# Reordered stages of the routed-expert tile pipeline on the tensor, scalar and vector engines

A Trainium2 kernel in raw Bass, reviewed for correctness before it was run.

## The reference

~~~python
import numpy as np
import jax
import jax.numpy as jnp
def _softmax(x, axis=-1):
    return jax.nn.softmax(x, axis=axis)
def _gelu(x):
    return jax.nn.gelu(x, approximate=True)
def _silu(x):
    return jax.nn.silu(x)
def _sigmoid(x):
    return jax.nn.sigmoid(x)
def _layernorm(x, axis=-1, eps=1e-05):
    m = jnp.mean(x, axis=axis, keepdims=True)
    v = jnp.var(x, axis=axis, keepdims=True)
    return (x - m) / jnp.sqrt(v + eps)
def _scatter_add(tgt, idx, src, axis=0):
    return tgt.at[idx].add(src)
def _segment_sum(src, seg, n):
    return jax.ops.segment_sum(src, seg, n)
kernel_name = 'mk_flamingo_gated_d1_seqx_r8_08fc00'
def setup_inputs(seed: int=0):
    np.random.seed(seed)
    _w = jnp.asarray
    def _rec_inputs():
        import jax
        import jax.numpy as jnp
        _rk = jax.random.key(seed)
        x = 7.22e-05 + 1 * jax.random.normal(jax.random.fold_in(_rk, 1), (64, 128, 128), jnp.float32)
        _lenS = 128 - jax.random.randint(jax.random.fold_in(_rk, 7), (64,), 0, max(1, 128 // 4) + 1, jnp.int32)
        _lenS2 = 77 - jax.random.randint(jax.random.fold_in(_rk, 8), (64,), 0, max(1, 77 // 4) + 1, jnp.int32)
        _ctx_768P = jax.random.normal(jax.random.fold_in(_rk, 11), (64, 16, 96), jnp.float32)
        _ctx_768c = jax.random.dirichlet(jax.random.fold_in(_rk, 511), 0.3 * jnp.ones((16,), jnp.float32), (64, 77))
        _ctx_768t = jnp.einsum('bsk,bkd->bsd', _ctx_768c, _ctx_768P)
        _ctx_768t = _ctx_768t * jax.lax.rsqrt(jnp.mean(jnp.square(_ctx_768t)) + 1e-12) * 0.953939
        ctx_768 = -0.000191848 + 0.999787 * (_ctx_768t + 0.3 * jax.random.normal(jax.random.fold_in(_rk, 611), (64, 77, 96), jnp.float32))
        _g = jax.random.normal(jax.random.fold_in(_rk, 9001), (2, 1), jnp.float32)
        _g = jnp.sign(_g) * jnp.maximum(jnp.abs(_g), 1.0) + (_g == 0) * 1.0
        g_xattn = _g[0]
        g_ffn = _g[1]
        return (x, ctx_768, g_xattn, g_ffn)
    x, ctx_768, g_xattn, g_ffn = _rec_inputs()
    def _L0_xattn_setup():
        import jax, jax.numpy as jnp
        import numpy as np
        NUM_HEADS = 16
        CLAMP = 10000.0
        key = jax.random.key(seed)
        ks = jax.random.split(key, 8)
        B, Nq, Nkv, Cq, Ckv = (4, 256, 256, 128, 96)
        s_q = 1.0 / np.sqrt(Cq)
        s_kv = 1.0 / np.sqrt(Ckv)
        return {'query': jax.random.normal(ks[0], (B, Nq, Cq), jnp.float32), 'key_value': jax.random.normal(ks[1], (B, Nkv, Ckv), jnp.float32), 'Wq': jax.random.normal(ks[2], (Cq, Cq), jnp.float32) * s_q, 'bq': jnp.zeros((Cq,), jnp.float32), 'Wk': jax.random.normal(ks[3], (Ckv, Cq), jnp.float32) * s_kv, 'bk': jnp.zeros((Cq,), jnp.float32), 'Wv': jax.random.normal(ks[4], (Ckv, Cq), jnp.float32) * s_kv, 'bv': jnp.zeros((Cq,), jnp.float32), 'Wo': jax.random.normal(ks[5], (Cq, Cq), jnp.float32) * s_q, 'bo': jnp.zeros((Cq,), jnp.float32)}
    _L0_xattn_all = _L0_xattn_setup()
    _L0_xattn_in = {k: v for k, v in _L0_xattn_all.items() if k in ('Wq', 'bq', 'Wk', 'bk', 'Wv', 'bv', 'Wo', 'bo')}
    del _L0_xattn_all
    def _L0_ffn_setup():
        import jax, jax.numpy as jnp
        import numpy as np
        TOPK = 4
        key = jax.random.key(seed)
        ks = jax.random.split(key, 9)
        B, T, D = (4, 256, 128)
        E, H = (32, 128)
        HS = H * TOPK
        s = lambda k, shape, fan: jax.random.normal(k, shape, dtype=jnp.float32) / np.sqrt(fan)
        return {'x': jax.random.normal(ks[0], (B, T, D), dtype=jnp.float32), 'router_w': s(ks[1], (E, D), D), 'router_bias': jnp.zeros((E,), dtype=jnp.float32), 'gate_w': s(ks[2], (E, H, D), D), 'up_w': s(ks[3], (E, H, D), D), 'down_w': s(ks[4], (E, D, H), H), 'sgate_w': s(ks[5], (HS, D), D), 'sup_w': s(ks[6], (HS, D), D), 'sdown_w': s(ks[7], (D, HS), HS)}
    _L0_ffn_all = _L0_ffn_setup()
    _L0_ffn_in = {k: v for k, v in _L0_ffn_all.items() if k in ('router_w', 'router_bias', 'gate_w', 'up_w', 'down_w', 'sgate_w', 'sup_w', 'sdown_w')}
    del _L0_ffn_all
    return {'x': x, 'ctx_768': ctx_768, 'g_xattn': g_xattn, 'g_ffn': g_ffn, 'L0_xattn_Wq': _L0_xattn_in['Wq'], 'L0_xattn_bq': _L0_xattn_in['bq'], 'L0_xattn_Wk': _L0_xattn_in['Wk'], 'L0_xattn_bk': _L0_xattn_in['bk'], 'L0_xattn_Wv': _L0_xattn_in['Wv'], 'L0_xattn_bv': _L0_xattn_in['bv'], 'L0_xattn_Wo': _L0_xattn_in['Wo'], 'L0_xattn_bo': _L0_xattn_in['bo'], 'L0_ffn_router_w': _L0_ffn_in['router_w'], 'L0_ffn_router_bias': _L0_ffn_in['router_bias'], 'L0_ffn_gate_w': _L0_ffn_in['gate_w'], 'L0_ffn_up_w': _L0_ffn_in['up_w'], 'L0_ffn_down_w': _L0_ffn_in['down_w'], 'L0_ffn_sgate_w': _L0_ffn_in['sgate_w'], 'L0_ffn_sup_w': _L0_ffn_in['sup_w'], 'L0_ffn_sdown_w': _L0_ffn_in['sdown_w']}
def reference(x, ctx_768, g_xattn, g_ffn, L0_xattn_Wq, L0_xattn_bq, L0_xattn_Wk, L0_xattn_bk, L0_xattn_Wv, L0_xattn_bv, L0_xattn_Wo, L0_xattn_bo, L0_ffn_router_w, L0_ffn_router_bias, L0_ffn_gate_w, L0_ffn_up_w, L0_ffn_down_w, L0_ffn_sgate_w, L0_ffn_sup_w, L0_ffn_sdown_w):
    import jax
    import jax.numpy as jnp
    def _L0_xattn_ref(query, key_value, Wq, bq, Wk, bk, Wv, bv, Wo, bo):
        import jax, jax.numpy as jnp
        import numpy as np
        NUM_HEADS = 16
        CLAMP = 10000.0
        B, Nq, Cq = query.shape
        Nkv = key_value.shape[1]
        H = NUM_HEADS
        D = Cq // H
        scale = D ** (-0.5)
        q = (query @ Wq + bq).reshape(B, Nq, H, D).transpose(0, 2, 1, 3)
        k = (key_value @ Wk + bk).reshape(B, Nkv, H, D).transpose(0, 2, 1, 3)
        v = (key_value @ Wv + bv).reshape(B, Nkv, H, D).transpose(0, 2, 1, 3)
        attn = jnp.einsum('bhqd,bhkd->bhqk', q, k) * scale
        attn = jnp.clip(attn, -CLAMP, CLAMP)
        attn = jax.nn.softmax(attn, axis=-1)
        attn = jnp.where(jnp.any(jnp.isnan(attn)), jnp.asarray(1.0 / Nkv, attn.dtype), attn)
        x = jnp.einsum('bhqk,bhkd->bqhd', attn, v).reshape(B, Nq, Cq)
        return x @ Wo + bo
    def _L0_ffn_ref(x, router_w, router_bias, gate_w, up_w, down_w, sgate_w, sup_w, sdown_w):
        import jax, jax.numpy as jnp
        import numpy as np
        TOPK = 4
        B, T, D = x.shape
        flat = x.reshape(B * T, D)
        logits = flat.astype(jnp.float32) @ router_w.T + router_bias
        scores = jax.nn.softmax(logits, axis=-1)
        topk_scores, topk_idx = jax.lax.top_k(scores, TOPK)
        topk_scores = topk_scores / jnp.clip(topk_scores.sum(axis=-1, keepdims=True), 1e-12, None)
        h = jax.nn.silu(jnp.einsum('nd,ehd->neh', flat, gate_w)) * jnp.einsum('nd,ehd->neh', flat, up_w)
        expert_out = jnp.einsum('neh,edh->ned', h, down_w)
        sel = jnp.take_along_axis(expert_out, topk_idx[:, :, None], axis=1)
        out = (sel * topk_scores.astype(flat.dtype)[:, :, None]).sum(axis=1)
        out = out + jax.nn.silu(flat @ sgate_w.T) * (flat @ sup_w.T) @ sdown_w.T
        return out.reshape(B, T, D)
    x = x + jnp.tanh(g_xattn[0]) * _L0_xattn_ref(_layernorm(x, axis=-1), ctx_768, L0_xattn_Wq, L0_xattn_bq, L0_xattn_Wk, L0_xattn_bk, L0_xattn_Wv, L0_xattn_bv, L0_xattn_Wo, L0_xattn_bo)
    x = x + jnp.tanh(g_ffn[0]) * _L0_ffn_ref(_layernorm(x, axis=-1), L0_ffn_router_w, L0_ffn_router_bias, L0_ffn_gate_w, L0_ffn_up_w, L0_ffn_down_w, L0_ffn_sgate_w, L0_ffn_sup_w, L0_ffn_sdown_w)
    return x
_drawn_inputs = setup_inputs
def setup_inputs(seed=0):
    import zlib
    import numpy as np
    out = dict(_drawn_inputs(seed))
    spreads = {'L0_xattn_bq': (0.0, 0.1),
     'L0_xattn_bk': (0.0, 0.1),
     'L0_xattn_bv': (0.0, 0.1),
     'L0_xattn_bo': (0.0, 0.1),
     'L0_ffn_router_bias': (0.0, 0.1)}
    factors = {}
    for name, (base, spread) in spreads.items():
        noise = np.random.default_rng([zlib.crc32(name.encode()), seed]).standard_normal(out[name].shape)
        drawn = base * np.exp(spread * noise) if base else spread * noise
        out[name] = jnp.asarray(drawn.astype(out[name].dtype))
    for name, factor in factors.items():
        out[name] = (out[name] * factor).astype(out[name].dtype)
    return out
~~~

## The kernel before

This version passed the check below.

Parts that the change does not touch are left out, as marked.

~~~python
from contextlib import ExitStack
import concourse.bass as bass
from concourse import mybir
F32 = mybir.dt.float32
BF16 = mybir.dt.bfloat16
U32 = mybir.dt.uint32
I32 = mybir.dt.int32
ALU = mybir.AluOpType
ACT = mybir.ActivationFunctionType
AX_X = mybir.AxisListType.X
B, T, D = 64, 128, 128
NKV, CKV = 77, 96
NH = 16
HD = D // NH
CLAMP = 10000.0
EPS = 1e-5
E, H = 32, 128
TOPK = 4
HS = 512
NS = HS // 128
TOKENS = B * T
CHUNKS = B // 4
ROW = D + 1
STRIDE = TOKENS + 128
DUMMY = E * STRIDE
XROWS = DUMMY + 128
TILES = 288
U3 = 8
TG = TILES // U3
PADS_SP = 20
NOWHERE = 1 << 20
C_ID, C_TRI, C_ONE, C_IOTA, C_EOFF, C_T, C_DEST, C_STEP, C_PADD, C_P, C_MASK, C_IND, C_END = (
    0, 128, 256, 384, 416, 448, 458, 462, 466, 467, 468, 472, 484)
W_Q, W_O, W_R, W_SG, W_SU, W_SD, W_END = 0, 128, 256, 288, 800, 1312, 1824
V_RB, V_BO, V_BQ, V_GX, V_GF, V_END = 0, 32, 160, 161, 162, 163
GH = 4
NG = NH // GH
GK = GH * NKV
CH = -(-GK // 128)
LASTCH = GK - 128 * (CH - 1)
FILLS = NG * CH // 4
GC = GH * HD + GH
GS = 4 * GC
PROBS = NG * GK + 128 * CH - GK
def build(nc, x, ctxT, wk, wv, wts, vecs, consts, gu, dn, out):
    x_rows = nc.dram_tensor("x_rows", (XROWS, ROW), F32).ap()
    y_rows = nc.dram_tensor("y_rows", (TOKENS * TOPK, D), F32).ap()
    row_dram = nc.dram_tensor("row_dram", (TG, U3), I32).ap()
    exp_dram = nc.dram_tensor("exp_dram", (TG, U3 + 2), I32).ap()
    with ExitStack() as stack:
        def sb(name, shape, dt=F32):
            return stack.enter_context(nc.sbuf_tensor(name, shape, dt))
        def sem(name):
            return stack.enter_context(nc.semaphore(name))
# ... lines 55 to 145 left out
        ps = stack.enter_context(nc.psum_tensor("ps", [128, 8, 512], F32))
# ... lines 147 to 157 left out
        S = {n: sem(n) for n in names.split()}
# ... lines 159 to 164 left out
        xin_in, y_sent = sems("xin_in", U3), sems("y_sent", U3)
        xT_p, xT_d, gu_p, sg_d, h_d, hT_p, hT_d, dn_p, y_d, didx_d = (sems(n, 4) for n in (
            "xT_p", "xT_d", "gu_p", "sg_d", "h_d", "hT_p", "hT_d", "dn_p", "y_d", "didx_d"))
        yld_in, out_sent = sems("yld_in"), sems("out_sent")
        sg_p, ssg_d, hs_d, sy_p, take_d, acc_d = (sem(n) for n in ("sg_p", "ssg_d", "hs_d", "sy_p", "take_d", "acc_d"))
        def need(eng, s, count):
            if not isinstance(count, int) or count > 0:
                eng.wait_ge(s, count)
        passed = sem("passed")
        def need_first(eng, s, count):
            need(eng, s, count)
            if not isinstance(count, int):
                eng.sem_inc(passed, 1)
        def pipeline(eng, step):
# ... lines 179 to 185 left out
        def upto(m, u, each, slots=2):
            return each * ((m - u) // slots) if isinstance(m, int) else each // slots * (m - u)
        def counts(eng, j, last=0, dma=False):
            per_body, each = (1, 16) if dma else (U3 // 4, 1)
            return [each * (per_body * j + k) if isinstance(j, int) else eng.snap(each * (per_body * j + k))
                    for k in range(last + 1)]
        def tile_done(eng, places, n, u):
            need(eng, places[u % len(places)], n[u // len(places) + 1])
        def numbers(eng, table, j, n, top):
# ... lines 195 to 199 left out
        def _(sp):
# ... lines 201 to 214 left out
            def step(i, u, has):
                if has(2) and not (isinstance(i, int) and i < 0):
                    need(sp, kv_p, i + 1)
                    sp.dma_start(ctx_sb[:, u, :], ctxT[:, bass.ds((i + 2) * NKV, NKV)]).then_inc(ctx_in[u], 16)
# ... lines 219 to 224 left out
            with sp.Fori(0, PADS_SP) as e:
                first = sp.value_load(basei[0:1, bass.ds(e, 1)], min_val=0, max_val=XROWS - 128)
                sp.dma_start(x_rows[bass.ds(first, 128), :], pad[:, :]).then_inc(t_padded, 16)
            sp.wait_ge(t_tab, 2)
            sp.dma_start(row_dram, tab_r[0:TG, :]).then_inc(t_store, 16)
# ... lines 230 to 238 left out
            def load_tiles(j):
                firsts = numbers(sp, rows_sb, j, U3, XROWS - 128)
                n = counts(sp, j - 1, U3 // 4) if not isinstance(j, int) or j else [0] * U3
                for u in range(U3):
                    tile_done(sp, didx_d, n, u)
                    sp.dma_start(xin[:, u, :], x_rows[bass.ds(firsts[u], 128), :]).then_inc(xin_in[u], 16)
            load_tiles(0)
# ... lines 246 to 269 left out
        def _(pool):
# ... lines 271 to 277 left out
            def step(i, u, has):
                o = 1 - u
                if isinstance(i, int) and i in (-2, 0, 2):
                    for q in {-2: (0,), 0: (1,), 2: (2, 3)}[i]:
                        pool.wait_ge(s_x[q], 16)
# ... lines 283 to 315 left out
            def scatter(n, u):
                if u % 2 == 0:
                    need_first(pool, y_d[(u + 1) % 4], n[(u + 1) // 4 + 1])
                nc.gpsimd.indirect_dma_start(
                    y_rows, bass.IndirectOffsetOnAxis(ap=didx[:, u:u + 1], axis=0), y_sb[:, u, :], None,
# ... lines 321 to 326 left out
        def _(act):
# ... lines 328 to 353 left out
                    need(act, relu_d, 2 * i + n + 1)
                    nc.scalar.activation(p, p, ACT.Exp, scale=-1.0).then_inc(exp_d, 1)
                if has(-1):
                    fill(0)
                if has(1):
                    need(act, xnT_p, i + 2)
                    need(act, q_p, i)
                    nc.scalar.copy(xnT[:, o, :], ps_f[:, 0:T]).then_inc(xnT_d, 1)
                if has(-2):
                    need(act, oT_p, i - 1)
                    need(act, y_p, i - 2)
                    nc.scalar.copy(oT[:, :], ps_b[:, 0:T]).then_inc(oT_d, 1)
                if has(-3):
                    need(act, ntop_d, i - 2)
                    need(act, gate_d, i - 3)
                    nc.scalar.activation(e4[:, :], top[:, 0:TOPK], ACT.Exp, bias=ntop[:, :],
                                         accum_out=se4[:, :]).then_inc(e4_d, 1)
                if has(-1):
                    fill(1)
                if has(1):
                    need(act, q_p, i + 2)
                    need(act, s_p, 2 * i)
                    for g in range(NG):
                        c = slice(GH * HD * g, GH * HD * (g + 1))
                        r = nc.scalar.activation(qT[c, o, g, :], ps_f[c, 0:T], ACT.Identity, bias=bq_s[c, :],
                                                 scale=HD ** -0.5)
                    r.then_inc(q_d, 1)
                if has(0):
                    relu(0)
                if has(-1):
                    fill(2)
                if has(-2):
                    need(act, mv2_d, i - 1)
                    need(act, x2_d, i - 2)
                    nc.scalar.activation(lv2[:, :], mv2[:, 1:2], ACT.Ln, bias=eps[:, :]).then_inc(lv2_d, 1)
                    need(act, lv2_d, i - 1)
                    nc.scalar.activation(rs2[:, :], lv2[:, :], ACT.Exp, scale=-0.5).then_inc(rs2_d, 1)
                if has(0):
                    relu(1)
                if has(0):
                    exp(0)
                if has(1):
                    need(act, vt_p, i + 2)
                    need(act, pv_p, FILLS * i)
                    nc.scalar.copy(vt[:, o, 0:CH - 1, :, 0:GH * HD],
                                   ps_f[:, 0:(CH - 1) * D].rearrange("p (c g d) -> p c g d", c=CH - 1, g=NG)
                                   ).then_inc(vt_d, 1)
                    nc.scalar.copy(vt[0:LASTCH, o, CH - 1, :, 0:GH * HD],
                                   ps_f[0:LASTCH, (CH - 1) * D:CH * D].rearrange("p (g d) -> p g d", g=NG)
                                   ).then_inc(vt_d, 1)
                if has(-2):
                    need(act, x2T_p, i - 1)
                    need(act, lg_p, i - 2)
                    nc.scalar.copy(x2T[:, :], ps_b[:, 0:T]).then_inc(x2T_d, 1)
                    nc.scalar.copy(x2T_all[:, bass.ds((i - 2) * T, T)], ps_b[:, 0:T]).then_inc(x2Ta_d, 1)
                if has(0):
                    exp(1)
            pipeline(act, step)
            nc.scalar.preload_act_table(ACT.Silu)
            def evac(n, u):
                tile_done(act, xT_p, n, u)
                nc.scalar.copy(xT[:, u % 2, :], bank[u % 2][:, 0:128]).then_inc(xT_d[u % 4], 1)
            def silu(n, u):
                tile_done(act, gu_p, n, u)
                nc.scalar.activation(sg[:, u % 2, :], bank[2 + u % 2][:, 0:H], ACT.Silu).then_inc(sg_d[u % 4], 1)
            def h_turned(n, u):
                tile_done(act, hT_p, n, u)
                nc.scalar.copy(hT[:, u % 2, :], bank[4 + u % 2][:, 0:128]).then_inc(hT_d[u % 4], 1)
            def body(j, first=False, last=False):
                n = counts(act, j, U3 // 4 + 1)
                for u in range(U3):
                    silu(n, u)
                    if not (last and u >= U3 - 2):
                        evac(n, u + 2)
                    if not (first and u == 0):
                        h_turned(n, u - 1)
            for u in range(2):
                evac(counts(act, 0, 1), u)
            body(0, first=True)
            with act.Fori(1, TG - 1) as j:
                body(j)
            body(TG - 1, last=True)
            h_turned(counts(act, TG - 1, U3 // 4), U3 - 1)
            def ssilu(n, u):
                need(act, sg_p, 2 * n + 1)
                need(act, hs_d, n - 1)
                nc.scalar.activation(ssg[:, u % 2, :], bank[u % 2][:, :], ACT.Silu).then_inc(ssg_d, 1)
            for n in range(4):
                ssilu(n, n)
            with act.Fori(1, B // 4) as j:
                for u in range(4):
                    ssilu(4 * j + u, u)
        @block.vector
        def _(dve):
            nc.vector.memset(prob[:, :, NG * GK:PROBS], 0.0).then_inc(s_zero, 1)
            nc.vector.memzero(vt[:, :, :, :, :]).then_inc(s_zero, 1)
            nc.vector.memzero(qT[:, :, :, :]).then_inc(s_zero, 1)
            nc.vector.memset(eps[:, :], EPS).then_inc(s_eps, 1)
            dve.wait_ge(s_cst, 16)
            nc.vector.tensor_copy(tri[:, :], cst[:, C_TRI:C_TRI + 128]).then_inc(s_tri, 1)
            nc.vector.tensor_copy(ones[:, :], cst[:, C_ONE:C_ONE + 128]).then_inc(s_tri, 1)
            nc.vector.tensor_copy(base[:, 0, :], cst[:, C_EOFF:C_EOFF + E]).then_inc(s_base0, 1)
            dve.wait_ge(s_zero, 3)
            for n in range(2):
                for g in range(NG):
                    r = nc.vector.tensor_copy(vt[:, n, :, g, GH * HD:GC],
                                              cst[:, C_IND:C_IND + CH * GH].rearrange("p (c a) -> p c a", c=CH))
            r.then_inc(s_zero, 1)
            dve.wait_ge(s_vec, 16)
            dve.wait_ge(s_tg, 1)
            nc.vector.tensor_scalar(bias2[:, :], vec[:, V_BO:V_BO + D], tg[:, 0:1], None, ALU.mult).then_inc(s_b2g, 1)
            dve.wait_ge(s_base0, 1)
            mask = cst[:, C_MASK:C_MASK + GH].unsqueeze(1).unsqueeze(3).broadcast_to([128, 2, GH, NKV])
            def step(i, u, has):
                o = 1 - u
                if isinstance(i, int) and i in (-2, 0, 2):
                    for q in {-2: (0,), 0: (1,), 2: (2, 3)}[i]:
                        dve.wait_ge(s_x[q], 16)
                if has(-2):
                    m = i - 2
                    ov = ps[:, 5:7, :].rearrange("p b n -> p (b n)")[:, 0:NG * GS].rearrange(
                        "p (g c) -> p g c", c=GS)
                    need(dve, pv_p, FILLS * (m + 1))
                    nc.vector.reciprocal(rden[:, :].rearrange("p (g a) -> p g a", a=GH),
                                         ov[:, :, GH * HD:GC]).then_inc(rden_d, 1)
                if has(2):
                    m = i + 2
                    nc.vector.bn_stats(st1[:, u, :], x_all[:, bass.ds(m * D, D)]).then_inc(st1_d, 1)
                if has(-2):
                    need(dve, rden_d, i - 1)
                    need(dve, oT_p, i - 2)
                    nc.vector.tensor_tensor(
                        o_sb[:, :].rearrange("p (g a d) -> p g a d", a=GH, d=HD),
                        ov[:, :, 0:GH * HD].rearrange("p g (a d) -> p g a d", a=GH),
                        rden[:, :].rearrange("p (g a) -> p g a", a=GH).unsqueeze(3).broadcast_to([128, NG, GH, HD]),
                        ALU.mult).then_inc(on_d, 1)
                if has(2):
                    need(dve, xn_d, i + 1)
                    need_first(dve, st1_d, i + 3)
                    nc.vector.bn_aggr(mv1[:, u, :], st1[:, u, :]).then_inc(mv1_d, 1)
                def maxima(n):
                    need(dve, s_p, 2 * i + n + 1)
                    nc.vector.reduce_max(mx[:, 2 * GH * n:2 * GH * (n + 1)].rearrange("p (g a) -> p g a", a=GH),
                                         ps[:, 2 * n:2 * n + 2, 0:GK].rearrange("p g (a k) -> p g a k", k=NKV),
                                         AX_X).then_inc(mx_d, 1)
                if has(0):
                    maxima(0)
                if has(1):
# ... lines 502 to 565 left out
                if has(-3):
                    m, v = i - 3, o
                    need(dve, pos_d, m + 1)
                    nc.vector.tensor_tensor(prod[:, :, :], onehot[:, :, :],
                                            pos[:, :].unsqueeze(1).broadcast_to([128, TOPK, E]),
                                            ALU.mult).then_inc(prod_d, 1)
                if has(-2):
                    m = i - 2
                    need(dve, rs2_d, m + 1)
                    need(dve, sent[u], upto(m, u, 64))
                    nc.vector.tensor_scalar(payload[:, u, :, 0:D], xi.unsqueeze(1).broadcast_to([128, TOPK, D]),
                                            mv2[:, 0:1], rs2[:, :], ALU.subtract, ALU.mult).then_inc(x2_d, 1)
                if has(-3):
                    m, v = i - 3, o
                    need(dve, prod_d, m + 1)
                    nc.vector.reduce_sum(slotf[:, :], prod[:, :, :], AX_X).then_inc(slotf_d, 1)
                    need(dve, e4_d, m + 1)
                    nc.vector.reciprocal(rse4[:, :], se4[:, :]).then_inc(rse_d, 1)
                    need(dve, slotf_d, m + 1)
                    nc.vector.tensor_copy(slot[:, v, :], slotf[:, :]).then_inc(slot_d, 1)
                    need(dve, rse_d, m + 1)
                    nc.vector.tensor_scalar(gates[:, bass.ds(m * TOPK, TOPK)], e4[:, :], rse4[:, :], tg[:, 1:2],
                                            ALU.mult, ALU.mult).then_inc(gate_d, 1)
            pipeline(dve, step)
            steps = [0]
            def link(ins):
                steps[0] += 1
                ins.then_inc(t_step, 1)
                dve.wait_ge(t_step, steps[0])
            last = base[:, B % 2, :]
            dve.wait_ge(base_d, B)
            nc.vector.tensor_copy(basei[:, :], base[0:1, B % 2, :]).then_inc(t_basei, 1)
            nc.vector.tensor_scalar(padidx[:, :], last, cst[:, C_P:C_P + 1], None, ALU.add).then_inc(t_padidx, 1)
            link(nc.vector.tensor_tensor(cnt[:, :], last, cst[:, C_EOFF:C_EOFF + E], ALU.subtract))
            link(nc.vector.tensor_scalar(cnti[:, :], cnt[:, :], 127.0, None, ALU.add))
            link(nc.vector.tensor_single_scalar(ntilei[:, :], cnti[:, :], 7, ALU.logical_shift_right))
            link(nc.vector.tensor_copy(ntile[:, :], ntilei[:, :]))
            link(nc.vector.tensor_tensor_scan(ends[:, :], cst[:, C_ONE:C_ONE + E], ntile[:, :], 0.0,
                                              ALU.mult, ALU.add))
            link(nc.vector.tensor_tensor(starts[:, :], ends[:, :], ntile[:, :], ALU.subtract))
            link(nc.vector.scalar_tensor_tensor(out=adj[:, :], in0=starts[:, :], scalar=-128.0,
                                                in1=cst[:, C_EOFF:C_EOFF + E], op0=ALU.mult, op1=ALU.add))
            tnum = cst[:, C_T:C_T + U3 + 2]
            wide = [128, U3 + 2, E]
            link(nc.vector.tensor_tensor(past[:, :, :], tnum.unsqueeze(2).broadcast_to(wide),
                                         ends[:, :].unsqueeze(1).broadcast_to(wide), ALU.is_ge))
            link(nc.vector.reduce_sum(et[:, :], past[:, :, :], AX_X))
            nc.vector.tensor_scalar(tab_e[:, :], et[:, :], float(E - 1), None, ALU.min).then_inc(t_tab, 1)
            half = [128, U3, E]
            link(nc.vector.tensor_scalar(valid[:, :], et[:, 2:], float(E), None, ALU.is_lt))
            link(nc.vector.tensor_tensor(oht[:, :, :], iota.unsqueeze(1).broadcast_to(half),
                                         et[:, 2:].unsqueeze(2).broadcast_to(half), ALU.is_equal))
            link(nc.vector.tensor_tensor(past[:, 0:U3, :], oht[:, :, :],
                                         adj[:, :].unsqueeze(1).broadcast_to(half), ALU.mult))
            link(nc.vector.reduce_sum(srow[:, :], past[:, 0:U3, :], AX_X))
            link(nc.vector.tensor_scalar(trow[:, :], tnum[:, 2:], 128.0, float(-DUMMY), ALU.mult, ALU.add))
            link(nc.vector.tensor_tensor(row2[:, :], trow[:, :], valid[:, :], ALU.mult))
            link(nc.vector.tensor_tensor(trow[:, :], row2[:, :], srow[:, :], ALU.add))
            nc.vector.tensor_scalar(tab_r[:, :], trow[:, :], float(DUMMY), None, ALU.add).then_inc(t_tab, 1)
            def hidden(n, u):
                tile_done(dve, sg_d, n, u)
                nc.vector.tensor_tensor(h[:, u % 2, :], sg[:, u % 2, :], bank[2 + u % 2][:, H:2 * H],
                                        ALU.mult).then_inc(h_d[u % 4], 1)
            def take_dest(n16, u):
                tile_done(dve, y_sent, n16, u - U3)
                nc.vector.tensor_copy(didx[:, u:u + 1], xin[:, u, D:ROW].bitcast(U32)).then_inc(didx_d[u % 4], 1)
            def result(n, u):
                tile_done(dve, dn_p, n, u)
                nc.vector.tensor_copy(y_sb[:, u % U3, :], bank[6 + u % 2][:, 0:D]).then_inc(y_d[u % 4], 1)
            def body(j, first=False):
                n, n16 = counts(dve, j, U3 // 4), counts(dve, j, dma=True)
                for u in range(U3):
                    if not (first and u < 2):
                        result(n, u - 2)
                    hidden(n, u)
                    take_dest(n16, u)
            body(0, first=True)
            with dve.Fori(1, TG) as j:
                body(j)
            for u in range(2):
                result(counts(dve, TG), u - 2)
            def shared_hidden(n, u):
                need(dve, ssg_d, n + 1)
                need(dve, sg_p, 2 * n + 2)
                need(dve, sy_p, 4 * (n - 1))
                nc.vector.tensor_tensor(hs[:, u % 2, :], ssg[:, u % 2, :], bank[2 + u % 2][:, :],
                                        ALU.mult).then_inc(hs_d, 1)
            def take(c, v):
                need(dve, out_sent[v], 8 * (c - v))
                for q in range(4):
                    need(dve, sy_p, 16 * c + 12 + q + 1)
                    nc.vector.scalar_tensor_tensor(out=acc[:, v, 0, q, :], in0=bank[4 + q][:, 0:D],
                                                   scalar=tg[:, 1:2], in1=x_all[:, bass.ds((4 * c + q) * D, D)],
                                                   op0=ALU.mult, op1=ALU.add).then_inc(take_d, 1)
            def combine(c, v, k):
                if k == 0:
                    need(dve, yld_in[v], 8 * (c - v) + 16)
                    need(dve, take_d, 4 * c + 4)
                else:
                    need(dve, acc_d, 4 * (TOPK * c + k))
                for q in range(4):
                    nc.vector.scalar_tensor_tensor(out=acc[:, v, (k + 1) % 2, q, :], in0=yld[:, v, q, k, :],
                                                   scalar=gates[:, bass.ds((4 * c + q) * TOPK + k, 1)],
                                                   in1=acc[:, v, k % 2, q, :], op0=ALU.mult,
                                                   op1=ALU.add).then_inc(acc_d, 1)
            for n in range(4):
                shared_hidden(n, n)
            for v in range(2):
                dve.wait_ge(yld_in[v], 16)
            def chunk(c, v):
                for u in range(4):
                    shared_hidden(4 * c + u, u)
                    if u == 0:
                        take(c - 1, 1 - v)
                    combine(c - 1, 1 - v, u)
            chunk(1, 1)
            chunk(2, 0)
            with dve.Fori(1, CHUNKS // 2 - 1) as j:
                chunk(2 * j + 1, 1)
                chunk(2 * j + 2, 0)
            chunk(CHUNKS - 1, 1)
            take(CHUNKS - 1, 1)
            for k in range(TOPK):
                combine(CHUNKS - 1, 1, k)
        @block.tensor
        def _(pe):
            pe.wait_ge(s_cst, 16)
            pe.wait_ge(s_w, 16)
            pe.wait_ge(s_wkv, 32)
            pe.wait_ge(s_vec, 16)
            pe.wait_ge(s_tri, 2)
            pe.wait_ge(s_zero, 4)
            def step(i, u, has):
                o = 1 - u
                def turn(f):
                    m = i - 1
                    need(pe, exp_d, 2 * m + (1 if f == 0 else 2))
                    need(pe, pt_d, FILLS * m + f)
                    for n in range(4):
                        g, c = divmod(4 * f + n, CH)
                        at = g * GK + 128 * c
                        r = nc.tensor.transpose(ps_p[:, n * T:(n + 1) * T], prob[:, o, at:at + 128], ident)
                    r.then_inc(pt_p, 1)
                def context(f):
                    m = i - 1
                    need(pe, pt_d, FILLS * m + f + 1)
                    if f == 0:
                        need(pe, vt_d, 2 * (m + 1))
# ... lines 714 to 735 left out
                for g in range(NG):
                    if g == 2:
                        keys_values()
                    if g == 2 and has(-3):
                        need(pe, x2Ta_d, i - 2)
                        nc.tensor.matmul(ps_b[:, 0:E], x2T[:, :], w[:, W_R:W_R + E], start=True,
                                         stop=True).then_inc(lg_p, 1)
                    if g == 2 and has(-1):
                        turn(0)
                    if g == 2 and has(0):
                        need(pe, diff_d, 2 * i)
                    if has(0):
                        r = nc.tensor.matmul(bank[g][:, 0:GK], qT[:, u, g, :],
                                             kvbd[:, u, 0, :, :].rearrange("p a k -> p (a k)"), start=True, stop=True)
                        if g % 2:
                            r.then_inc(s_p, 1)
                if has(1):
                    need(pe, kv_d, i + 2)
                    need(pe, xn_d, i + 2)
                    nc.tensor.transpose(ps_f[:, 0:T], xn[:, o, :], ident).then_inc(xnT_p, 1)
                if has(-2):
                    need(pe, on_d, i - 1)
                    need(pe, lg_d, i - 2)
                    nc.tensor.transpose(ps_b[:, 0:T], o_sb[:, :], ident).then_inc(oT_p, 1)
                if has(-1):
                    turn(1)
                if has(1):
                    need(pe, xnT_d, i + 2)
                    nc.tensor.matmul(ps_f[:, 0:T], w[:, W_Q:W_Q + D], xnT[:, o, :], start=True,
                                     stop=True).then_inc(q_p, 1)
                if has(-2):
                    need(pe, oT_d, i - 1)
                    nc.tensor.matmul(ps_b[:, 0:D], oT[:, :], w[:, W_O:W_O + D], start=True, stop=True).then_inc(y_p, 1)
                if has(-1):
                    context(0)
                if has(-3):
                    m = i - 3
                    need(pe, oh_d, m + 1)
                    need(pe, x1_d, m + 2 if has(-2) else 0)
                    for n, lhs in enumerate((tri, ones)):
                        for k in range(TOPK):
                            r = nc.tensor.matmul(ps_b[:, n * E:(n + 1) * E], lhs[:, :], onehot[:, k, :],
                                                 start=k == 0, stop=k == TOPK - 1)
                    r.then_inc(pre_p, 1)
                if has(-1):
                    turn(2)
                if has(1):
                    need(pe, q_d, i + 2)
                    for c in range(CH):
                        n = min(128, GK - 128 * c)
                        r = nc.tensor.transpose(
                            ps_f[0:n, c * D:(c + 1) * D],
                            kvbd[:, o, 1, :, :].rearrange("p a k -> p (a k)")[:, 128 * c:128 * c + n], ident)
                    r.then_inc(vt_p, 1)
                if has(-1):
                    context(1)
                if has(-1):
                    context(2)
                if has(-2):
                    need(pe, x2_d, i - 1)
                    need(pe, base_d, i - 2)
                    nc.tensor.transpose(ps_b[:, 0:T], payload[:, u, 0, 0:D], ident).then_inc(x2T_p, 1)
            pipeline(pe, step)
            pe.wait_ge(s_moe, 32)
            pe.wait_ge(t_load, 32)
            def turn_x(n16, u):
                tile_done(pe, xin_in, n16, u)
                nc.tensor.transpose(bank[u % 2][:, 0:128], xin[:, u % U3, 0:D], ident).then_inc(xT_p[u % 4], 1)
            def gate_up(n, u, e):
                tile_done(pe, xT_d, n, u)
                nc.tensor.matmul(bank[2 + u % 2][:, 0:2 * H], xT[:, u % 2, :], w_gu[:, bass.ds(e * (2 * H), 2 * H)],
                                 start=True, stop=True).then_inc(gu_p[u % 4], 1)
            def turn_h(n, u):
                tile_done(pe, h_d, n, u)
                nc.tensor.transpose(bank[4 + u % 2][:, 0:128], h[:, u % 2, :], ident).then_inc(hT_p[u % 4], 1)
            def down(n, u, e):
                tile_done(pe, hT_d, n, u)
                nc.tensor.matmul(bank[6 + u % 2][:, 0:D], hT[:, u % 2, :], w_dn[:, bass.ds(e * D, D)], start=True,
                                 stop=True).then_inc(dn_p[u % 4], 1)
            def tiles(j, first=False, last=False):
                es = numbers(pe, exps_sb, j, U3 + 2, E - 1)
                n, n16 = counts(pe, j, U3 // 4), counts(pe, j, 2, dma=True)
                for u in range(U3):
                    gate_up(n, u, es[u + 2])
                    if not (first and u < 2):
                        down(n, u - 2, es[u])
                    if not (last and u >= U3 - 2):
                        turn_x(n16, u + 2)
                    if not (first and u == 0):
                        turn_h(n, u - 1)
                return es
            for u in range(2):
                turn_x(counts(pe, 0, 1, dma=True), u)
            tiles(0, first=True)
            with pe.Fori(1, TG - 1) as j:
                tiles(j)
            es = tiles(TG - 1, last=True)
            n = counts(pe, TG - 1, U3 // 4)
            turn_h(n, U3 - 1)
            down(n, U3 - 2, es[U3])
            down(n, U3 - 1, es[U3 + 1])
            for u in range(4):
                pe.wait_ge(y_d[u], TILES // 4)
            pe.wait_ge(x2Ta_d, B)
            def shared_up(c, n, u):
                need(pe, ssg_d, n - 1)
                need(pe, hs_d, n - 1)
                for which, (at, bk) in enumerate(((W_SG, u % 2), (W_SU, 2 + u % 2))):
                    nc.tensor.matmul(bank[bk][:, :], w[:, at + 128 * u:at + 128 * (u + 1)],
                                     x2T_all[:, bass.ds(c * 512, 512)], start=True, stop=True).then_inc(sg_p, 1)
            def shared_down(n, u):
                need(pe, hs_d, n + 1)
                for q in range(4):
                    if u == 0:
                        need(pe, take_d, n - 4 + q + 1)
                    nc.tensor.matmul(bank[4 + q][:, 0:D], hs[:, u % 2, q * 128:(q + 1) * 128],
                                     w[:, W_SD + 128 * u:W_SD + 128 * (u + 1)], start=u == 0,
                                     stop=u == NS - 1).then_inc(sy_p, 1)
            shared_up(0, 0, 0)
            for u in range(1, 4):
                shared_up(0, u, u)
                shared_down(u - 1, u - 1)
            with pe.Fori(1, B // 4) as c:
                for u in range(4):
                    shared_up(c, 4 * c + u, u)
                    shared_down(4 * c + u - 1, (u - 1) % 4)
            shared_down(B - 1, 3)
def kernel(**inp):
    import numpy as np
    import concourse.bacc as bacc
    from concourse.bass_utils import run_bass_kernel_spmd as run
    def arr(name):
        return np.asarray(inp[name])
    def rep(v):
        return np.broadcast_to(v, (128, v.size))
    p = np.arange(128)
    f = np.float32
    consts = np.zeros((128, C_END), f)
    consts[:, C_ID:C_ID + 128] = np.eye(128, dtype=f)
    consts[:, C_TRI:C_TRI + 128] = (p[:, None] < p[None, :])
    consts[:, C_ONE:C_ONE + 128] = 1
    consts[:, C_IOTA:C_IOTA + E] = np.arange(E)
    consts[:, C_EOFF:C_EOFF + E] = np.arange(E) * STRIDE
    consts[:, C_T:C_T + U3 + 2] = U3 * p[:, None] + np.arange(-2, U3)
    consts[:, C_DEST:C_DEST + TOPK] = p[:, None] * TOPK + np.arange(TOPK)
    consts[:, C_STEP:C_STEP + TOPK] = T * TOPK
    consts[:, C_PADD] = NOWHERE
    consts[:, C_P] = p
    consts[:, C_MASK:C_MASK + GH] = (p[:, None] // HD % GH == np.arange(GH))
    row = p[:, None] + 128 * np.arange(CH)
    consts[:, C_IND:C_IND + CH * GH] = (row[:, :, None] // NKV == np.arange(GH)).reshape(128, -1)
    sd = arr("L0_ffn_sdown_w").T.reshape(NS, 128, D).transpose(1, 0, 2).reshape(128, HS)
    wts = np.concatenate([arr("L0_xattn_Wq"), arr("L0_xattn_Wo"), arr("L0_ffn_router_w").T,
                          arr("L0_ffn_sgate_w").T, arr("L0_ffn_sup_w").T, sd], axis=1)
    vecs = np.concatenate([rep(arr("L0_ffn_router_bias")), rep(arr("L0_xattn_bo")),
                           arr("L0_xattn_bq")[:, None], rep(arr("g_xattn")), rep(arr("g_ffn"))], axis=1)
    ctxT = np.ones((CKV + 1, B * NKV), f)
    ctxT[:CKV] = arr("ctx_768").transpose(2, 0, 1).reshape(CKV, B * NKV)
    wk, wv = (np.concatenate([arr("L0_xattn_W" + c), arr("L0_xattn_b" + c)[None, :]]) for c in "kv")
    gu = np.concatenate([arr("L0_ffn_gate_w"), arr("L0_ffn_up_w")], axis=1).transpose(2, 0, 1).reshape(D, E * 2 * H)
    dn = arr("L0_ffn_down_w").transpose(2, 0, 1).reshape(H, E * D)
    ins = {
        "x": arr("x"),
        "ctxT": ctxT, "wk": wk, "wv": wv,
        "wts": wts, "vecs": vecs, "consts": consts, "gu": gu, "dn": dn,
    }
    ins = {k: np.ascontiguousarray(v) for k, v in ins.items()}
    nc = bacc.Bacc("TRN2", target_bir_lowering=False, num_devices=1)
    aps = [nc.dram_tensor(f"in_{k}", v.shape, mybir.dt.from_np(v.dtype), kind="ExternalInput").ap()
           for k, v in ins.items()]
    out = nc.dram_tensor("out", (B, T, D), F32, kind="ExternalOutput").ap()
    build(nc, *aps, out)
    r = run(nc, [{f"in_{k}": v for k, v in ins.items()}], core_ids=[0])
    return r.results[0]["out"]
~~~

## The change

The routed-expert phase streams 288 tiles through transpose, gate/up, SiLU, hidden product, transpose, down projection and scatter, with two slots per stage up to the down projection. The change reorders each trip so that the steps on the critical chain come first. PE transposes the hidden tile before it prefetches x and runs the down projection. ACT evacuates that transpose before the next x, and DVE forms the hidden product before it copies out an older result. One wait on `y_d` is added in the PE epilogue, where the steady-state ordering runs out.

~~~diff
--- before.py
+++ after.py
@@ -422,12 +422,12 @@
             def body(j, first=False, last=False):
                 n = counts(act, j, U3 // 4 + 1)
                 for u in range(U3):
                     silu(n, u)
+                    if not (first and u == 0):
+                        h_turned(n, u - 1)
                     if not (last and u >= U3 - 2):
                         evac(n, u + 2)
-                    if not (first and u == 0):
-                        h_turned(n, u - 1)
             for u in range(2):
                 evac(counts(act, 0, 1), u)
             body(0, first=True)
             with act.Fori(1, TG - 1) as j:
@@ -634,12 +634,12 @@
                 nc.vector.tensor_copy(y_sb[:, u % U3, :], bank[6 + u % 2][:, 0:D]).then_inc(y_d[u % 4], 1)
             def body(j, first=False):
                 n, n16 = counts(dve, j, U3 // 4), counts(dve, j, dma=True)
                 for u in range(U3):
+                    hidden(n, u)
+                    take_dest(n16, u)
                     if not (first and u < 2):
                         result(n, u - 2)
-                    hidden(n, u)
-                    take_dest(n16, u)
             body(0, first=True)
             with dve.Fori(1, TG) as j:
                 body(j)
             for u in range(2):
@@ -816,14 +816,14 @@
                 es = numbers(pe, exps_sb, j, U3 + 2, E - 1)
                 n, n16 = counts(pe, j, U3 // 4), counts(pe, j, 2, dma=True)
                 for u in range(U3):
                     gate_up(n, u, es[u + 2])
+                    if not (first and u == 0):
+                        turn_h(n, u - 1)
+                    if not (last and u >= U3 - 2):
+                        turn_x(n16, u + 2)
                     if not (first and u < 2):
                         down(n, u - 2, es[u])
-                    if not (last and u >= U3 - 2):
-                        turn_x(n16, u + 2)
-                    if not (first and u == 0):
-                        turn_h(n, u - 1)
                 return es
             for u in range(2):
                 turn_x(counts(pe, 0, 1, dma=True), u)
             tiles(0, first=True)
@@ -832,8 +832,9 @@
             es = tiles(TG - 1, last=True)
             n = counts(pe, TG - 1, U3 // 4)
             turn_h(n, U3 - 1)
             down(n, U3 - 2, es[U3])
+            tile_done(pe, y_d, n, U3 - 3)
             down(n, U3 - 1, es[U3 + 1])
             for u in range(4):
                 pe.wait_ge(y_d[u], TILES // 4)
             pe.wait_ge(x2Ta_d, B)
~~~

## The check

The check is the build for the chip, then a run in the instruction-level simulator with its race detector on. The run must end, and the outputs must be finite and agree with the reference within bounds. The ways it can end:

A. it passes
B. a data race: two accesses to the same memory (SBUF, PSUM or DRAM) that nothing orders, a PSUM bank conflict among them
C. a semaphore race: a wait that different increments can meet, or an increment or clear that is not ordered with a wait and can change what the wait sees
D. deadlock or hang: instructions wait on each other for ever, whether the build finds the cycle, the simulator stops, or the run times out
E. NaN or inf turns up in an output or on the way
F. wrong values: finite, but they differ from the reference by more than the check allows
G. a read of memory that was never written or still holds another tile's data, or an access out of bounds
H. the build refuses the kernel: no space, an operand or instruction that the hardware rules do not allow, or a check of the builder such as low-precision accumulation
I. the chip stops the program with an error

## The review, before the run

In the loop, the two-slot stages wait only on their direct inputs. Every reuse of their slots there is protected indirectly, by program order on some engine, so each reuse has to be derived again for tile t.

New order in trip u:
- PE: `gate_up(u)`, `turn_h(u-1)`, `turn_x(u+2)`, `down(u-2)`.
- ACT: `silu(u)`, `h_turned(u-1)`, `evac(u+2)`.
- DVE: `hidden(u)`, `take_dest(u)`, `result(u-2)`.

**Least trusted: banks 6 and 7.** `down(t)` overwrites the bank that `result(t-2)` reads.
- Before, `result(t-2)` preceded `hidden(t)` on DVE. The chain `h_d(t)`, `turn_h(t)`, `hT_p`, `h_turned(t)`, `hT_d(t)` then carried that order to `down(t)`.
- Now `result(t-2)` follows `hidden(t)`, so that chain no longer covers it.
- The replacement is `turn_h(t+1)`, which now stands before `down(t)` in PE trip t+2. It waits for `hidden(t+1)` in DVE trip t+1, after `result(t-2)` in trip t.
- Example: `down(2)` runs in trip 4 after `turn_h(3)`. `hidden(3)` follows `result(0)`, which is in DVE trip 2.
- Across bodies: `down(n,-1)` at u=1 follows `turn_h(0)`. That waits for `hidden(0)` of body j, which follows `result(5)` of body j-1.

**Epilogue of the same banks.**
- `down(6)` needs `result(4)` from DVE trip 6. `turn_h(n, U3 - 1)` waits for `hidden(7)`, which comes after it.
- `down(7)` needs `result(5)`, which now follows `hidden(7)`, and there is no `turn_h(8)`. The new `tile_done(pe, y_d, n, U3 - 3)` closes this.
- Its numbers: semaphore 5%4=1, `n[2]`=2·35+2=72. Tile 285 is the 72nd of residue 1, so the wait names exactly that result.
- `result(5)` needs only `down(5)`, already issued in PE trip 7, so the wait does not block itself.

**Other reuses, all ordered**
- Banks 0/1: `turn_x(t)` follows `gate_up(t-2)`, which waited for `evac(t-2)`.
- Banks 2/3: `gate_up(t)` follows `turn_h(t-2)` in trip t-1. Its `h_d` wait covers `hidden(t-2)` and, through `sg_d`, `silu(t-2)`.
- Banks 4/5: `turn_h(t)` in trip t+1 follows `down(t-2)` in trip t, which waited for `hT_d(t-2)`.
- `xT`: `evac(t)` follows `silu(t-2)`, which waited for `gu_p(t-2)`.
- `sg`: `silu(t)` waits for `gate_up(t)`, which is after `turn_h(t-2)` and its `h_d` wait.
- `h`: `gu_p(t)` implies that `turn_h(t-2)` is complete. The Trainium skill's page on TensorE says matmuls complete in program order.
- `hT`: `hT_p(t)` implies that `down(t-2)` is complete, since it is last in trip t and `turn_h(t)` is in trip t+1.
- `xin`: `take_dest(t)` still follows `hidden(t)`, hence `turn_x(t)`, so the SP reload behind `didx_d` is safe.
- `y_sb`, `didx`: `take_dest(t)` waits for the scatter of t-8, two trips before `result(t)`. The paired scatter waits for `y_d(u+1)`, later than both `take_dest` calls.

**Deadlock.**
- In trip u, `turn_h(u-1)` needs only `hidden(u-1)`; `down(u-2)` needs `h_turned(u-2)` from ACT trip u-1.
- `result(u-2)` needs `down(u-2)`, whose inputs never need `hidden(u+1)`.
- `take_dest(u)` needs the scatter of u-8, whose latest input is `result(u-7)` in DVE trip u-5.
- The load feeding `turn_x(u+2)` needs `take_dest(u-6)`. Every edge points backwards.

**Counts.** The `first` and `last` guards moved with their calls. Each stage still increments each of its four semaphores 72 times. Each compute semaphore has one producing engine, so no wait can be met by a different increment.

**Phase boundaries.** PE still waits for all four `y_d` at 72 before shared work reuses the banks. The first `turn_h` and `down` come after waits on ACT and DVE work that follows the attention phase.

**Values.** `es[u]` for `down(u-2)` and `es[u + 2]` for `gate_up(u)` are unchanged. No operand, shape or dtype changes.

Chances: A 94%, B 3%, C 0.5%, D 1%, E 0.3%, F 0.5%, G 0.2%, H 0.4%, I 0.1%.

Forecast: A

## The result

The version passed the check.

## An earlier try

An earlier version of this change failed with a data race:

~~~text
PsumBankConflict: PSUM bank conflict (core 0): PE WRITE(ps) and the earlier DVE READ(ps) both use PSUM bank 7, partitions 0-31, and nothing orders them: the earlier instruction is DVE instruction #2626 and engine PE is only synchronized with DVE instructions through #2624. Two engines may not access one 2048-byte PSUM bank within the same 32-partition quadrant at the same time, reads included and whether or not their bytes overlap (here partitions 0-127 on DVE and 0-127 on PE): the bank is one single-ported RAM per partition and the hardware does not arbitrate. On trn2 the NEFF runs to completion and NRT reports TRAINIUM_NC_ERROR_TYPE_PSUM_COLLISION (NRT_EXEC_COMPLETED_WITH_ERR, code 1004), a colliding read can return corrupted data and a colliding Activation or DVE write is mostly dropped; measured for every pairing of a PE write, an Activation read or write and a DVE read or write in one block, clean across quadrants and across banks. Order the two with a semaphore wait, or put them on different banks. (neuron-cc's scheduler fences such pairs, in a pass concourse does not run; Tile serializes the accesses to each PSUM bank.)
[cut]
~~~

From that version to this one:

~~~diff
--- before.py
+++ after.py
@@ -827,18 +827,19 @@
             for u in range(2):
                 turn_x(counts(pe, 0, 1, dma=True), u)
             tiles(0, first=True)
             with pe.Fori(1, TG - 1) as j:
                 tiles(j)
             es = tiles(TG - 1, last=True)
             n = counts(pe, TG - 1, U3 // 4)
             turn_h(n, U3 - 1)
             down(n, U3 - 2, es[U3])
+            tile_done(pe, y_d, n, U3 - 3)
             down(n, U3 - 1, es[U3 + 1])
             for u in range(4):
                 pe.wait_ge(y_d[u], TILES // 4)
             pe.wait_ge(x2Ta_d, B)
             def shared_up(c, n, u):
                 need(pe, ssg_d, n - 1)
                 need(pe, hs_d, n - 1)
                 for which, (at, bk) in enumerate(((W_SG, u % 2), (W_SU, 2 + u % 2))):
                     nc.tensor.matmul(bank[bk][:, :], w[:, at + 128 * u:at + 128 * (u + 1)],
~~~

## Which parts matter

Each of these was run through the same check:

- the change without its part at lines 426 to 429 (from `if not (last and u >= U3 - 2):`) of the kernel before: passed the check
- the change without its part at lines 638 to 641 (from `if not (first and u < 2):`) of the kernel before: passed the check
- the change without its part at lines 820 to 825 (from `if not (first and u < 2):`) of the kernel before: failed with a data race ("PsumBankConflict: PSUM bank conflict (core 0): PE WRITE(ps) and the earlier DVE READ(ps) both use PSUM bank 6, partitions 0-31, and nothing orders them: the earlier instruction is DVE instruction #1771 and engine PE is only synchronized with DVE instructions through #1769. Two engines may not access one 2048-byte PSUM bank within the same 32-partition quadrant at the same time, reads included and whether or not their bytes overlap (here partitions 0-127 on DVE and 0-127 on PE): the bank is one single-ported RAM per partition and the hardware does not arb")

## Why

**Banks 6 and 7 in the loop.** `down` for tile t writes `bank[6 + u % 2]`, which `result` for tile t-2 reads. No wait inside `down` names that read: it waits only on `hT_d`.

In the old DVE order `result(n, u - 2)` stood before `hidden(n, u)`. PE's wait on `h_d` for tile t in `turn_h` therefore also covered the copy of tile t-2.

The new DVE order puts the copy after `hidden(n, u)` and `take_dest(n16, u)`, so that wait now stops short of it. The new PE order makes up for this. In trip t+2, `turn_h(n, u - 1)` handles tile t+1 and stands before `down(n, u - 2, es[u])`, which handles tile t. Its `h_d` wait needs `hidden` of tile t+1, one DVE trip after the copy of tile t-2.

The run with the PE part left out decides this. With the new DVE order and the old PE order, the check reported a PE write against a DVE read on bank 6. PE was synchronized through DVE instruction #1769 and the read was #1771. Bank 6 belongs to even tiles; the first even reuse is `down` of tile 2 over `result` of tile 0. The message does not name the tile.

**The last tile.** `down(n, U3 - 1, es[U3 + 1])` has no later `turn_h` before it. The last `h_d` wait, in `turn_h(n, U3 - 1)`, covers `hidden` of u=7, but `result` of u=5 now follows that on DVE.

The added line `tile_done(pe, y_d, n, U3 - 3)` waits for that copy directly: semaphore 5 % 4 = 1, count n[2] = 2·35 + 2 = 72. Tile 285 gives the 72nd increment of `y_d[1]`. The earlier try differed only by lacking this line. It failed on bank 7, the bank of odd tiles, with PE synchronized through #2624 and the read at #2626.

`down(n, U3 - 2, es[U3])` needs no such line. It reuses the bank read by `result` of u=4, which is in DVE trip 6, before `hidden` of u=7.

**Slips next to the passing line (not run).** Naming `U3 - 4` would wait for tile 284, whose copy comes one trip too early, and the race would remain. With `U3 - 1`, PE would wait for the copy of tile 287, while the `down` that feeds this copy stands after the wait in PE's own order. That wait would never end.

**What the parts show.** The change without its DVE part passed. With `result` back before `hidden`, the `turn_h` wait covers the copy again, and the added wait is more than needed. The change without its ACT part passed too, so the ACT order is not what orders these banks. The moved DVE copy creates the need; the PE order and the epilogue wait meet it.

**Not settled.** Only banks 6 and 7 are tested by a failing run. Banks 0 to 5, `xT`, `sg`, `h` and `hT` rest on reading the code and on the pass. No run shows whether the new order is faster. The DVE instruction numbers are not counted out to trips here.

## On a chip

The pass says nothing of run time on a chip, and no chip run is shown. The Trainium skill's PSUM page says the hardware does not arbitrate when two engines use one bank in the same 32-partition quadrant at once, so a chip run depends on the same semaphore order that the race detector accepted.

## The review in hindsight

The review forecast a pass and was right. The deciding step was naming banks 6 and 7 as least trusted and seeing that the old protection was indirect: "Now `result(t-2)` follows `hidden(t)`, so that chain no longer covers it." It then found the replacement in `turn_h(t+1)` standing before `down(t)`, which the run without the PE part confirms.

It also treated the epilogue separately. "`down(7)` needs `result(5)`, which now follows `hidden(7)`, and there is no `turn_h(8)`" is a gap of the kind the earlier try fell into: bank 7, a PE write against a DVE read. The review worked the wait out to `y_d[1]` at 72 and checked that it could not block itself. No real flaw shows in those steps. Its list of the other reuses agrees with the pass, but no run with a part left out tests them one by one.

## What to carry to other kernels

When a step is moved on one engine, list every buffer or PSUM bank whose reuse was protected only by that step standing before a signalled one, and find the wait that covers it now. Reorderings on two engines can depend on each other: here the new DVE order failed with the old PE order, and passed with the new PE order once the epilogue wait was added. Check the epilogue on its own, because a wait that belongs to the next trip's work is missing for the last tile.
